# A change to a kernel

A Trainium2 kernel in Tile for eight cores. Each change is traced through the code before it is run; then its result is given, and at the end why.

## The inputs

From the reference program:

~~~python
kernel_name = 'mk_vit_tower_d2_tok_img512_r4_e273f9'
~~~

The reference program's inputs, by name, type and shape, before any split over the cores:

~~~text
x: bfloat16 [128, 2, 104, 104]
L0_tok_gamma: bfloat16 [10, 104, 104]
L0_tok_beta: bfloat16 [10, 104, 104]
L0_tok_W: bfloat16 [128, 10, 8, 8]
L0_tok_b: bfloat16 [128]
L0_attn_positions: bfloat16 [256, 128]
L0_attn_scales: bfloat16 [256]
L0_attn_values: bfloat16 [256, 128]
L0_attn_W_out: bfloat16 [128, 128]
L0_attn_b_out: bfloat16 [128]
L0_ffn_weight: bfloat16 [128, 128]
L1_ffn_router_w: bfloat16 [64, 128]
L1_ffn_bias: bfloat16 [64]
L1_ffn_shared_w_gate: bfloat16 [2, 64, 128]
L1_ffn_shared_w_up: bfloat16 [2, 64, 128]
L1_ffn_shared_w_down: bfloat16 [2, 128, 64]
L1_ffn_w_gate: bfloat16 [64, 64, 128]
L1_ffn_w_up: bfloat16 [64, 64, 128]
L1_ffn_w_down: bfloat16 [64, 128, 64]
~~~

## The kernel

This version passes the check below. Parts that the changes do not touch are left out, as marked.

~~~python
import numpy as np
import concourse.bass as bass
from concourse import mybir
FP = mybir.dt.float32
BF = mybir.dt.bfloat16
HF = mybir.dt.float16
FR = mybir.dt.float32r
AL = mybir.AluOpType
AF = mybir.ActivationFunctionType
AX = mybir.AxisListType
NB = 16
NP = 169
T = NB * NP
U = 338
NU = T // U
TT = 114
TO = (0, 112, 224)
E = 64
CAP = 4056.0
GRP = [list(range(8))]
GU = 128
LP = NB * 2 * 1352 + 2 * GU
def input_shard_spec():
    return {"x": (("core_a", "core_b", "hbm"), None, None, None)}
def kernel(tc, ins, outs):
    nc = tc.nc
    out = outs[0]
    V, S, G, PE, SY = nc.vector, nc.scalar, nc.gpsimd, nc.tensor, nc.sync
    outf = out[:, :, :].rearrange("b t d -> (b t) d")
    mask_np = np.ones((80, 117), np.float32)
    for s in range(5):
        for dy in range(8):
            m = np.ones(117, np.float32)
            if s in (1, 2) and dy >= 4:
                m[12] = 0
            if s in (3, 4) and dy < 4:
                m[0] = 0
            if s in (1, 3):
# ... lines 39 to 44 left out
    for p in range(128):
# ... lines 46 to 48 left out
        ind_np[p, 2, b] = float(q == 3)
    utr_np = (np.arange(338)[None, :] >= np.arange(TT)[:, None]).astype(np.float32)
    tri_np = np.zeros((8, 64, 8), np.float32)
    for k in range(8):
        tri_np[k, :, :k] = 1
    vv = np.ones(128) / np.sqrt(128.0)
    cen = np.eye(128) - np.outer(vv, vv)
    w_ = vv.copy()
    w_[127] -= 1.0
    rot = (np.eye(128) - 2.0 * np.outer(w_, w_) / (w_ @ w_)) @ cen
# ... lines 59 to 70 left out
    scr = nc.dram_tensor("scr", (8, LP), BF)
    gbs = nc.dram_tensor("gbs", (2, 8, 13520), BF)
    gates_d = nc.dram_tensor("gates_d", (E, T), BF)
    SC = float(1.0 / np.sqrt(512.0))
    x = ins["x"]
    with tc.sbuf_pool(name="cst", bufs=1) as C:
        man = {mybir.EngineType.PE, mybir.EngineType.Activation, mybir.EngineType.DVE, mybir.EngineType.Pool}
        pro = tc.manual_schedule()
        pro.__enter__()
        zt = C.tile([8, GU], BF, name="zt")
        V.memset(zt[:], 0.0)
        natp = tc.sbuf_pool(name="nt", bufs=2, side="right")
        NT = natp.__enter__()
        xs2 = NT.tile([128, 2, 26, 104], BF, name="xs2", tag="nat")
# ... lines 85 to 87 left out
        identf = C.tile([128, 128], FP, name="identf")
        identb = C.tile([128, 128], BF, name="identb")
        identh = C.tile([128, 128], HF, name="identh")
        cmat = C.tile([128, 128], FR, name="cmat")
        S.dma_start(out=scr[:, 0:GU], in_=zt[:])
        S.dma_start(out=scr[:, LP - GU:], in_=zt[:])
        S.dma_start(out=identf[:], in_=ident_d[:, :])
        for k, nm_ in enumerate(("L0_tok_gamma", "L0_tok_beta")):
            G.dma_start(out=gbs[k].rearrange("d (r x) -> d r x", x=104), in_=ins[nm_][:, :, :].rearrange("c (py dy) x -> dy (c py) x", dy=8))
        onesm = C.tile([128, 128], BF, name="onesm")
        V.memset(onesm[:], 1.0 / 128)
        onesf = C.tile([128, 128], FP, name="onesf")
        V.memset(onesf[:], 1.0)
        onesm1 = C.tile([1, 128], BF, name="onesm1")
        V.memset(onesm1[:], 1.0)
        eps5 = C.tile([128, 1], FP, name="eps5")
        V.memset(eps5[:], 1e-5)
        lsc = C.tile([128, 1], FP, name="lsc")
        V.memset(lsc[:], float(0.5 * np.log(SC)))
        c01 = C.tile([128, 1], FP, name="c01")
        V.memset(c01[:], 0.1)
        e7 = C.tile([128, 1], FP, name="e7")
        V.memset(e7[:], 1e-7)
        VW = C.tile([128, 2, 128], HF, name="VW")
        VWc = C.tile([128, 2, 128], HF, name="VWc")
        wq = C.tile([128, 128], BF, name="wq")
        wcs = C.tile([128, 1], FP, name="wcs")
        rwT = C.tile([128, 64], BF, name="rwT")
        rb = C.tile([128, 64], BF, name="rb")
        WG = C.tile([128, 33, 128], BF, name="WG")
        WU = C.tile([128, 33, 128], BF, name="WU")
        WD = C.tile([128, 33, 128], BF, name="WD")
        h = C.tile([128, T], FR, name="h")
        hf = h[:].bitcast(FP)
        x2 = C.tile([128, T], FP, name="x2")
        x4 = C.tile([128, T], HF, name="x4")
        triT = C.tile([64, 8], FP, name="triT")
        am = C.tile([128, NU], FP, name="am")
        ga = C.tile([128, 4], FP, name="ga")
        utr = C.tile([TT, 338], BF, name="utr")
        psum = tc.psum_pool(name="ps", bufs=2)
        PS = psum.__enter__()
        def pmid(n):
            return PS.tile([128, 512], FP, name=n, tag="b", bufs=4)
        def ppc(n):
            return PS.tile([128, 512], FP, name=n, tag="pc", bufs=3)
        def schedule(gens, order):
            for g_ in gens:
                next(g_)
            for d in order:
                next(gens[int(d, 36)], None)
            assert all(next(g_, None) is None for g_ in gens)
        work = tc.sbuf_pool(name="wk", bufs=4)
        W = work.__enter__()
        def layernorm(sl, n, cm, bias=0.0):
            yield
            pc = ppc("pc")
            PE.matmul(pc[:, 0:n], cm[:], h[:, sl], start=True, stop=True)
            rs_ = yield from variance(pc, n, bias=bias)
            return pc, rs_
        def variance(pc, n, par=False, bias=0.0):
            yield
            sq = W.tile([128, U], HF, name="sq")
            S.activation(sq[:, 0:n], pc[:, 0:n], AF.Square)
            yield
            pv = PS.tile([128, 512], FP, name="pv", tag="v", bufs=1)
            rs_ = W.tile([128, U], FP, name="rs_")
            PE.matmul(pv[:, 0:n], onesm[:], sq[:, 0:n], start=True, stop=True)
            yield
            S.activation(rs_[:, 0:n], pv[:, 0:n], AF.Ln, bias=eps5[:])
            yield
            S.activation(rs_[:, 0:n], rs_[:, 0:n], AF.Exp, scale=-0.5, bias=bias)
            return rs_
        wap = tc.sbuf_pool(name="wa", bufs=3)
        WA = wap.__enter__()
        cvp = tc.sbuf_pool(name="cv", bufs=1)
        P = cvp.__enter__()
        wn = P.tile([128, 640], BF, name="wn")
        S.dma_start(out=wn[:], in_=ins["L0_tok_W"][:, :, :, :].rearrange("e c a b -> e (c a b)"))
        ind = P.tile([128, 3, 16], FP, name="ind")
        S.dma_start(out=ind[:], in_=ind_d[:, :].rearrange("p (a b) -> p a b", a=3))
        mk = P.tile([80, 1352], BF, name="mk")
        mkt = P.tile([80, 117], BF, name="mkt")
        S.dma_start(out=mkt[:], in_=mask_d[:, :])
        cmr = P.tile([128, 128], FR, name="cmr")
        cmr32 = P.tile([128, 128], FP, name="cmr32")
        S.dma_start(out=cmr32[:], in_=rot_d[:, :])
        pn = P.tile([128, 2, 128], BF, name="pn")
        S.dma_start(out=pn[:], in_=ins["L0_attn_positions"][:, :].rearrange("(a p) d -> p a d", p=128))
        S.preload_act_table_set("natural_log_exp_and_others")
        bcol = P.tile([128, 1], BF, name="bcol")
        row = P.tile([1, 512], HF, name="row")
        gam = P.tile([80, 1352], BF, name="gam")
        bet = P.tile([80, 1352], BF, name="bet")
        xgb = [P.tile([128, 2, 1352], HF, name=f"xgb{i}") for i in range(4)]
        x1b = [P.tile([128, U], HF, name=f"x1b{i}") for i in range(3)]
        wT = P.tile([128, 8, 128], BF, name="wT")
# ... lines 185 to 189 left out
        xt = P.tile([80, NB, 1352], BF, name="xt")
        sv = scr[:, :]
        def load_xt(b0, nb, q, lo=0, hi=18):
            k = 0
            for s, (ysh, xsh) in enumerate(((0, 0), (4, -4), (4, 4), (-4, -4), (-4, 4))):
                for cc in range(2):
                    for dyd, nd in (((0, 8),) if s == 0 else ((0, 4), (4, 4))):
                        ysrc = dyd + ysh
                        base = GU + (ysrc // 8) * 104 + xsh + cc * 1352 + b0 * 2704
                        a = bass.AP(tensor=sv.tensor, offset=(ysrc % 8) * LP + base, ap=[[LP, nd], [2704, nb], [1, 1352]])
                        p0 = s * 16 + cc * 8 + dyd
                        if lo <= k < hi:
                            q.dma_start(out=xt[p0:p0 + nd, b0:b0 + nb], in_=a)
                        k += 1
        load_xt(0, 4, SY, 0, 12)
        vn = P.tile([128, 2, 128], BF, name="vn")
        SY.dma_start(out=vn[:], in_=ins["L0_attn_values"][:, :].rearrange("(a p) d -> p a d", p=128))
        won = P.tile([128, 128], BF, name="won")
# ... lines 208 to 211 left out
        load_xt(0, 4, G, 15, 18)
        for k, t_ in enumerate((gam, bet)):
            G.dma_start(out=t_[:], in_=bass.AP(tensor=gbs[:, :, :].tensor, offset=k * 108160, ap=[[1352, 10], [13520, 8], [1, 1352]]))
        posT = P.tile([128, 256], HF, name="posT")
        onesq = P.tile([128, 256], HF, name="onesq")
        vT_ = P.tile([128, 384], BF, name="vT_")
        wnv = wn[:].rearrange("e (k dx) -> e k dx", dx=8)
        pw = PS.tile([128, 1024], BF, name="pw", tag="b", bufs=4)
        for dx in range(8):
            PE.transpose(pw[0:80, dx * 128:dx * 128 + 128], wnv[:, :, dx], identb[:])
        bo = P.tile([1, 128], BF, name="bo")
        SY.dma_start(out=bo[:], in_=ins["L0_attn_b_out"][:].rearrange("(o d) -> o d", o=1))
        sc1 = P.tile([128, 256], BF, name="sc1")
# ... lines 225 to 230 left out
        wf = P.tile([128, 128], BF, name="wf")
        SY.dma_start(out=wf[:], in_=ins["L0_ffn_weight"][:, :])
        rwn = P.tile([64, 128], BF, name="rwn")
        SY.dma_start(out=rwn[:], in_=ins["L1_ffn_router_w"][:, :])
        SY.dma_start(out=rb[:], in_=ins["L1_ffn_bias"][:].rearrange("(o d) -> o d", o=1).to_broadcast([128, 64]))
        st = P.tile([128, 2, 9], FP, name="st")
        xjunk = NT.tile([128, 26, 104], BF, name="xjunk", tag="nat")
        S.activation(xs2[:, 1], xs2[:, 0], AF.Square, accum_out=st[:, 1, 0:1])
        S.activation(xjunk[:], xs2[:, 0], AF.Copy, accum_out=st[:, 0, 0:1])
        S.copy(wT[0:80].rearrange("p a b -> p (a b)"), pw[0:80, :])
        pt = PS.tile([128, 1024], BF, name="ptp", tag="b", bufs=4)
        for a in range(2):
            PE.transpose(pt[:, a * 128:a * 128 + 128], pn[:, a, :], identb[:])
        p32 = P.tile([128, 256], FP, name="p32")
        S.activation(p32[:], pt[:, 0:256], AF.Copy, scale=-2.0)
        p2 = P.tile([128, 256], FP, name="p2")
# ... lines 247 to 251 left out
        def red(i, ysl, xsl):
            V.tensor_reduce(out=st[:, :, i:i + 1], in_=xs2[:, :, ysl, xsl], axis=AX.XY, op=AL.add)
# ... lines 254 to 264 left out
        st2 = P.tile([128, 2, 4], FP, name="st2")
        rs = P.tile([128, 2, 16], FP, name="rs")
        def s_(i):
            return st[:, :, i:i + 1]
        V.tensor_tensor(out=st2[:, :, 0:1], in0=s_(1), in1=s_(2), op=AL.add)
        V.tensor_scalar(out=st2[:, :, 1:2], in0=s_(0), scalar1=5.0, scalar2=None, op0=AL.mult)
        V.scalar_tensor_tensor(out=st2[:, :, 0:1], in0=st2[:, :, 0:1], scalar=-2.0, in1=st2[:, :, 1:2], op0=AL.mult, op1=AL.add)
        V.tensor_tensor(out=s_(5), in0=s_(5), in1=s_(6), op=AL.add)
        V.scalar_tensor_tensor(out=st2[:, :, 1:2], in0=s_(3), scalar=-2.0, in1=s_(5), op0=AL.mult, op1=AL.subtract)
        V.tensor_tensor(out=s_(7), in0=s_(7), in1=s_(8), op=AL.add)
        V.scalar_tensor_tensor(out=st2[:, :, 2:3], in0=s_(4), scalar=-2.0, in1=s_(7), op0=AL.mult, op1=AL.subtract)
# ... lines 276 to 279 left out
        V.tensor_tensor(out=mk[:].rearrange("p (a b) -> p a b", a=13), in0=mkt[:, 0:13, None].to_broadcast([80, 13, 104]), in1=mkt[:, None, 13:117].to_broadcast([80, 13, 104]), op=AL.mult)
        pst = pmid("pst")
        PE.matmul(pst[:, 0:32], onesf[:], rs[:].rearrange("p a b -> p (a b)"), start=True, stop=True)
        gm = mk
        V.tensor_tensor(out=gm[:], in0=gam[:], in1=mk[:], op=AL.mult)
        mom = P.tile([128, 2, 16], FP, name="mom")
        V.tensor_scalar(out=mom[:].rearrange("p a b -> p (a b)"), in0=pst[:, 0:32], scalar1=1.0 / 108160, scalar2=None, op0=AL.mult)
        nm = P.tile([128, 16], FP, name="nm")
        rst = P.tile([128, 16], FP, name="rst")
        V.tensor_scalar(out=nm[:], in0=mom[:, 0, :], scalar1=-1.0, scalar2=None, op0=AL.mult)
        V.tensor_tensor(out=rst[:], in0=nm[:], in1=nm[:], op=AL.mult)
        V.tensor_tensor(out=rst[:], in0=mom[:, 1, :], in1=rst[:], op=AL.subtract)
        S.activation(rst[:], rst[:], AF.Ln, bias=e7[:])
        S.activation(rst[:], rst[:], AF.Exp, scale=-0.5)
        pp = ppc("pp")
        PE.matmul(pp[0:1, 0:256], onesf[:, 0:1], p2[:], start=True, stop=True)
        pq = pmid("pq")
        PE.matmul(pq[:, 0:256], cmr32[:], p32[:], start=True, stop=False)
        prow = P.tile([1, 256], FP, name="prow")
        S.activation(prow[:], pp[0:1, 0:256], AF.Copy, scale=0.25)
        hi = P.tile([1, 256], HF, name="hi")
        S.copy(hi[:], prow[:])
        lo = P.tile([1, 256], HF, name="lo")
        G.tensor_tensor(out=lo[:], in0=prow[:], in1=hi[:], op=AL.subtract)
        gv = gam[:].rearrange("p (py x) -> p py x", x=104)
        bv = bet[:].rearrange("p (py x) -> p py x", x=104)
        Wg = P.tile([128, NP], FP, name="Wg")
        Wb = P.tile([128, NP], FP, name="Wb")
        pgb = pmid("pgb")
        for dx in range(8):
            PE.matmul(pgb[:, 0:169], wT[0:80, dx, :], gv[:, :, dx::8], start=dx == 0, stop=dx == 7)
        pgb2 = pmid("pgb2")
        for dx in range(8):
            PE.matmul(pgb2[:, 0:169], wT[0:80, dx, :], bv[:, :, dx::8], start=dx == 0, stop=dx == 7)
        def mul_image(b, e_, k=None):
            c = slice(0, 1352) if k is None else slice(k * 676, k * 676 + 676)
            e_.tensor_tensor(out=xgb[b // 2 % 4][0:80, b % 2, c], in0=xt[:, b, c], in1=gm[:, c], op=AL.mult)
        nmr = P.tile([128, 16], FP, name="nmr")
        V.tensor_tensor(out=nmr[:], in0=nm[:], in1=rst[:], op=AL.mult)
        mul_image(0, V)
        mul_image(1, V)
        bf32 = P.tile([128, 1], FP, name="bf32")
        V.tensor_copy(bf32[:], bcol[:])
        V.tensor_copy(Wg[:], pgb[:, 0:169])
        V.tensor_scalar(out=Wb[:], in0=pgb2[:, 0:169], scalar1=bf32[:, 0:1], scalar2=None, op0=AL.add)
        mul_image(2, V)
        mul_image(3, V)
        wts = (("L1_ffn_w_gate", "L1_ffn_shared_w_gate", WG), ("L1_ffn_w_up", "L1_ffn_shared_w_up", WU), ("L1_ffn_w_down", "L1_ffn_shared_w_down", WD))
        nats = {}
        def load_weights(k):
            nm_, sh_, W_ = wts[k]
            nat = NT.tile([128, 33, 128], BF, name="nat", tag="nat")
            if W_ is WD:
                SY.dma_start(out=nat[:, 0:32, :].rearrange("p j (e f) -> p (j e) f", e=2), in_=ins[nm_][:, :, :].rearrange("e d f -> d e f"))
                SY.dma_start(out=nat[:, 32, :].rearrange("p (e f) -> p e f", e=2), in_=ins[sh_][:, :, :].rearrange("e d f -> d e f"))
            else:
                SY.dma_start(out=nat[:, 0:32, :], in_=ins[nm_][:, :, :].rearrange("(j e) f d -> (e f) j d", e=2))
                SY.dma_start(out=nat[:, 32, :], in_=ins[sh_][:, :, :].rearrange("e f d -> (e f) d"))
            nats[k] = nat
# ... lines 339 to 341 left out
        def prep():
# ... lines 343 to 353 left out
            pt = PS.tile([128, 1024], BF, name="ptw", tag="b", bufs=4)
# ... lines 355 to 357 left out
            yield
            S.copy(vT_[:], pt[:, 0:384])
            for a in range(2):
                yield
                pv = pmid("pvw")
                PE.matmul(pv[:, 0:128], vT_[:, a * 128:a * 128 + 128], vT_[:, 256:384], start=True, stop=False)
                PE.matmul(pv[:, 0:128], onesm1[:], bo[:], start=False, stop=True)
                yield
                S.copy(VW[:, a, :], pv[:, 0:128])
                yield
                vmean = P.tile([128, 1], FP, name=f"vmean{a}")
# ... lines 369 to 371 left out
        def prep_ffn():
            yield
            wam = P.tile([128, 1], FP, name="wam")
            V.tensor_reduce(out=wam[:], in_=wf[:], axis=AX.X, op=AL.max, apply_absolute_value=True)
            yield
            pa = pmid("pa2")
            PE.transpose(pa[0:1, 0:128], wam[:], identf[:])
            yield
            am1 = P.tile([1, 1], FP, name="am1")
            V.tensor_reduce(out=am1[:], in_=pa[0:1, 0:128], axis=AX.X, op=AL.max)
            V.tensor_scalar(out=am1[:], in0=am1[:], scalar1=1e-12, scalar2=None, op0=AL.max)
            yield
            pb = pmid("pb2")
            PE.matmul(pb[:, 0:1], onesf[0:1, :], am1[:], start=True, stop=True)
            yield
            wsr = P.tile([128, 2], FP, name="wsr")
            V.tensor_copy(wsr[:, 0:1], pb[:, 0:1])
            V.reciprocal(wsr[:, 1:2], wsr[:, 0:1])
            ws = P.tile([128, 1], FP, name="ws")
# ... lines 391 to 395 left out
            pr = PS.tile([128, 1024], BF, name="pr", tag="b", bufs=4)
# ... lines 397 to 400 left out
        def pool_images():
            for u in range(NU):
# ... lines 403 to 407 left out
                off = WA.tile([128, U], FP, name="off")
# ... lines 409 to 412 left out
                offs[u] = off
                if u >= 2 and u % 2 == 0:
                    for k in range(2):
                        yield
                        mul_image(2 * u + 1, G, k)
        def phase_a(u):
# ... lines 419 to 426 left out
            xv = xgb[u % 4][:].rearrange("p b (py x) -> p (b py) x", x=104)
            pcv = pmid("pcv")
            for dx in range(8):
                PE.matmul(pcv[:, 0:U], wT[:, dx, :], xv[:, :, dx::8], start=dx == 0, stop=dx == 7)
# ... lines 431 to 439 left out
            x1q = WA.tile([128, U], HF, name="x1q")
            G.tensor_tensor(out=x1q[:], in0=x1[:], in1=x1[:], op=AL.mult)
            yield
            pds = [pmid("pd0"), pmid("pd1")]
            dd = WA.tile([TT, 768], FP, name="dd", bufs=4)
            for k in range(3):
                o = pds[k // 2][0:TT, (k % 2) * 256:(k % 2) * 256 + 256]
                PE.matmul(o, x1[:, TO[k]:TO[k] + TT], posT[:], start=True, stop=False)
                PE.matmul(o, x1q[:, TO[k]:TO[k] + TT], onesq[:], start=False, stop=True)
            yield
            V.tensor_scalar(out=dd[:, 0:512], in0=pds[0][0:TT, :], scalar1=1e-18, scalar2=None, op0=AL.max)
            V.tensor_scalar(out=dd[:, 512:768], in0=pds[1][0:TT, 0:256], scalar1=1e-18, scalar2=None, op0=AL.max)
            yield
            S.activation(dd[:], dd[:], AF.Ln)
            yield
            S.activation(dd[:], dd[:], AF.Exp, scale=0.5)
            yield
            S.activation(dd[:], dd[:], AF.Ln, bias=c01[0:TT])
            yield
            S.activation(dd[:], dd[:], AF.Exp, scale=-1.0)
            yield
            mx = WA.tile([TT, 3], FP, name="mx")
            sm = WA.tile([TT, 3], FP, name="sm")
            for k in range(3):
                ks = slice(k * 256, k * 256 + 256)
                V.tensor_tensor_reduce(out=dd[:, ks], in0=dd[:, ks], in1=sc1[0:TT], scale=1.0, scalar=-3.0e38, op0=AL.mult, op1=AL.max, accum_out=mx[:, k:k + 1])
            yield
            V.tensor_scalar(out=mx[:], in0=mx[:], scalar1=-1.0, scalar2=None, op0=AL.mult)
            yield
            ee = WA.tile([TT, 768], HF, name="ee")
# ... lines 470 to 479 left out
            aT = WA.tile([128, 2, U], HF, name="aT")
            pt = PS.tile([128, 2, 512], HF, name="pt2", tag="b", bufs=4)
            for k in range(3):
                for a in range(2):
                    PE.transpose(pt[:, a, TO[k]:TO[k] + TT], ee[:, k * 256 + a * 128:k * 256 + a * 128 + 128], identh[0:TT, 0:TT])
            yield
            pc = ppc("pc")
            PE.matmul(pc[:, 0:U], cmat[:], h[:, sl], start=True, stop=False)
            yield
            V.tensor_copy(aT[:], pt[:, :, 0:U])
            yield
            for a in range(2):
                PE.matmul(pc[:, 0:U], VWc[:, a, :], aT[:, a, :], start=False, stop=a == 1)
            po = pmid("po0")
            for a in range(2):
                PE.matmul(po[:, 0:U], VW[:, a, :], aT[:, a, :], start=a == 0, stop=a == 1)
            yield
            V.tensor_tensor(out=h[:, sl], in0=hf[:, sl], in1=po[:, 0:U], op=AL.add)
            rs_ = yield from variance(pc, U, True)
            yield
            V.tensor_tensor(out=x2[:, sl], in0=pc[:, 0:U], in1=rs_[:], op=AL.mult)
            yield
            V.tensor_reduce(out=am[:, u:u + 1], in_=x2[:, sl], axis=AX.X, op=AL.max, apply_absolute_value=True)
        def background():
            for k in range(3):
                W_ = wts[k][2]
                for j0 in range(0, 33, 8):
# ... lines 507 to 509 left out
                    pt = PS.tile([128, 1024], BF, name="pte", tag="b", bufs=4)
# ... lines 511 to 513 left out
                    yield
                    if j0 == 32 and W_ is WD:
                        (V.tensor_scalar_mul if ev else S.mul)(W_[:, 32, :], pt[:, 0:128], 0.5)
                    else:
                        (V.tensor_copy if ev else S.copy)(W_[:, j0:j0 + n, :].rearrange("p a b -> p (a b)"), pt[:, 0:n * 128])
        with tc.manual_schedule(engines=man):
            schedule([phase_a(u) for u in range(2)] + [prep()] + [phase_a(u) for u in range(2, NU)] + [pool_images(), prep_ffn()],
                ('9222229990022122231900001110144100011221000066110867999349993933315544384003335715669900011445533466'
                 '55566311448553300045a114453aaaaa59977466611533847748aa0770004431105331156677730080448688678678871117'
                 '5551333568173338444477738433555837844458777766687446688554476665587766555768888776657888676688888'))
            ax1 = P.tile([128, 1], FP, name="ax1")
            V.tensor_reduce(out=ax1[:], in_=am[:], axis=AX.X, op=AL.max)
            ev = P.tile([128, 8, 1], FP, name="ev")
            with tc.collective(replica_groups=GRP, shared_outs=[ev[:]], sems=1) as cc:
                (recv,) = cc.sems
                cc.remote_dma_broadcast_einops(ev[:], ax1[:], remote_sem=recv, repeat="R p f -> S p R f")
                cc.wait_inc(recv, 16, acquire=[ev[:]])
            bg = background()
            for _ in range(12):
                next(bg)
            load_weights(2)
            for _ in range(2):
                next(bg)
            amc = P.tile([128, 1], FP, name="amc")
            V.tensor_reduce(out=amc[:], in_=ev[:].rearrange("p a b -> p (a b)"), axis=AX.X, op=AL.max)
            pa = pmid("pa3")
            PE.transpose(pa[0:1, 0:128], amc[:], identf[:])
            g1 = P.tile([1, 1], FP, name="g1")
            V.tensor_reduce(out=g1[:], in_=pa[0:1, 0:128], axis=AX.X, op=AL.max)
            V.tensor_scalar(out=g1[:], in0=g1[:], scalar1=1e-12, scalar2=None, op0=AL.max)
            pb = pmid("pb3")
            PE.matmul(pb[:, 0:1], onesf[0:1, :], g1[:], start=True, stop=True)
            V.tensor_copy(ga[:, 0:1], pb[:, 0:1])
            V.reciprocal(ga[:, 1:2], ga[:, 0:1])
            V.tensor_scalar(out=ga[:, 2:3], in0=ga[:, 1:2], scalar1=448.0, scalar2=None, op0=AL.mult)
            V.tensor_scalar(out=ga[:, 3:4], in0=ga[:, 0:1], scalar1=wcs[:, 0:1], scalar2=1.0 / 448.0, op0=AL.mult, op1=AL.mult)
        cvp.__exit__(None, None, None)
        wap.__exit__(None, None, None)
        rtp = tc.sbuf_pool(name="rt", bufs=1, reuse_waits="tile")
        R = rtp.__enter__()
        wbp = tc.sbuf_pool(name="wb", bufs=3, reuse_waits="tile")
        WB = wbp.__enter__()
        vT = R.tile([64, T], BF, name="vT")
        rk = R.tile([64, T], FP, name="rk")
        def phase_b(u):
            sl = slice(u * U, (u + 1) * U)
            hs = h[:, sl]
            hsf = hf[:, sl]
            yield
            xs = WB.tile([128, U], FP, name="xs")
            V.tensor_scalar(out=xs[:], in0=x2[:, sl], scalar1=ga[:, 2:3], scalar2=None, op0=AL.mult)
            xq = WB.tile([128, U], BF, name="xq")
            q_ = e4m3(nc, WB, xq[:], xs, [128, U], "x")
            for d_ in (0.42, 0.42, 0.25):
                yield
                next(q_)
            yield
            po = pmid("pof")
            PE.matmul(po[:, 0:U], wq[:], xq[:], start=True, stop=True)
            yield
            V.scalar_tensor_tensor(out=hs, in0=po[:, 0:U], scalar=ga[:, 3:4], in1=hsf, op0=AL.mult, op1=AL.add)
# ... lines 575 to 579 left out
            yield
            pc = ppc("pc")
            for b in range(2):
                PE.matmul(pc[:, b * 169:b * 169 + 169], cmat[:], h[:, u * U + b * 169:u * U + b * 169 + 169], start=b == 0, stop=False, skip_group_check=True)
            for b in range(2):
                if b:
                    yield
                for r in range(2):
                    PE.matmul(pc[:, b * 169:b * 169 + 169], xtks[u][:, b, r, :], ets[u][:, b, r, 0:169], start=False, stop=r == 1, skip_group_check=True)
            rs_ = yield from variance(pc, U)
            yield
            x4f = WB.tile([128, U], FP, name="x4f")
            V.tensor_tensor(out=x4f[:], in0=pc[:, 0:U], in1=rs_[:], op=AL.mult)
            yield
            G.tensor_copy(x4[:, sl], x4f[:])
            yield
            xlo = WB.tile([128, U], HF, name="xlo")
            G.tensor_tensor(out=xlo[:], in0=x4f[:], in1=x4[:, sl], op=AL.subtract)
            yield
            pl = pmid("pl")
            lgt = WB.tile([TT, 3, 64], FP, name="lgt")
            for k in range(3):
                PE.matmul(pl[0:TT, k * 64:k * 64 + 64], x4[:, u * U + TO[k]:u * U + TO[k] + TT], rwT[:], start=True, stop=False)
                PE.matmul(pl[0:TT, k * 64:k * 64 + 64], xlo[:, TO[k]:TO[k] + TT], rwT[:], start=False, stop=True)
            yield
            m8 = WB.tile([TT, 3, 8], FP, name="m8", bufs=8)
            V.tensor_tensor(out=lgt[:], in0=pl[0:TT, 0:192].rearrange("p (a b) -> p a b", a=3), in1=rb[0:TT, None, :].to_broadcast([TT, 3, 64]), op=AL.add)
            yield
            for k in range(3):
                V.max(m8[:, k, :], lgt[:, k, :])
            msk = WB.tile([TT, 3, 64], BF, name="msk", bufs=8)
            eg = WB.tile([TT, 6, 64], FP, name="eg", bufs=8)
            gn = WB.tile([TT, 3, 64], BF, name="gn", bufs=8)
            s6 = WB.tile([TT, 6], FP, name="s6", bufs=8)
            yield
            G.tensor_tensor(out=eg[:, 3:6], in0=lgt[:], in1=m8[:, :, 0:1].to_broadcast([TT, 3, 64]), op=AL.subtract)
            yield
            V.tensor_tensor(out=msk[:], in0=lgt[:], in1=m8[:, :, 5:6].to_broadcast([TT, 3, 64]), op=AL.is_ge)
            yield
            prk = pmid("prk")
            PE.matmul(prk[0:64, 0:U], msk[0:112, 0], utr[0:112, 0:U], start=True, stop=False)
            PE.matmul(prk[0:64, 112:U], msk[0:112, 1], utr[0:112, 0:U - 112], start=False, stop=False)
            PE.matmul(prk[0:64, 224:U], msk[:, 2], utr[:, 0:U - 224], start=False, stop=True)
            yield
            S.activation(eg[:, 0:3], eg[:, 3:6], AF.Exp)
            nexp.append(u)
            if len(nexp) == NU:
                S.preload_act_table_set("silu_and_others")
            yield
            G.tensor_tensor(out=eg[:, 3:6], in0=eg[:, 0:3], in1=msk[:], op=AL.mult)
            yield
            if u:
                S.activation(rk[:, sl], prk[0:64, 0:U], AF.Identity, bias=rk[:, u * U - 1:u * U])
            else:
                S.copy(rk[:, sl], prk[0:64, 0:U])
            yield
            V.tensor_reduce(out=s6[:], in_=eg[:], axis=AX.X, op=AL.add)
            yield
            V.scalar_tensor_tensor(out=s6[:, 3:6], in0=s6[:, 0:3], scalar=1e-9, in1=s6[:, 3:6], op0=AL.mult, op1=AL.add)
            yield
            V.reciprocal(s6[:, 3:6], s6[:, 3:6])
            yield
            G.tensor_tensor(out=gn[:], in0=eg[:, 3:6], in1=s6[:, 3:6].rearrange("p (a b) -> p a b", b=1).to_broadcast([TT, 3, 64]), op=AL.mult)
            yield
            pt = PS.tile([128, 1024], BF, name="plT", tag="b", bufs=4)
            for k in range(3):
                PE.transpose(pt[0:64, TO[k]:TO[k] + TT], gn[:, k], identb[0:TT, 0:TT])
            yield
            S.copy(vT[:, sl], pt[0:64, 0:U])
        nexp = []
        x3s = [WB.tile([128, U + 4], HF, name="x3", bufs=NU) for u in range(NU)]
        ens = [WB.tile([86, 2, 2, 172], HF, name="en", bufs=NU) for u in range(NU)]
        xtks = [WB.tile([86, 2, 2, 128], HF, name="xtk", bufs=NU) for u in range(NU)]
        ets = [WB.tile([86, 2, 2, 170], HF, name="et", bufs=NU) for u in range(NU)]
        def image(u, b):
            x3, en, xtk, et = x3s[u], ens[u][:, b], xtks[u][:, b], ets[u][:, b]
            yield
            pss = pmid("ps0")
            for k in range(2):
                o = b * 169 + k * 86
                PE.matmul(pss[0:86, k * 169:k * 169 + 169], x3[:, o:o + 86], x3[:, b * 169:b * 169 + 169], start=True, stop=True, skip_group_check=True)
            yield
            nm2 = WB.tile([86, 2], FP, name="nm2", bufs=16)
            V.tensor_reduce(out=nm2[:], in_=pss[0:86, 0:338].rearrange("p (k n) -> p k n", k=2), axis=AX.X, op=AL.max, negate=True)
            yield
            rsum = WB.tile([86, 2], FP, name="rsum", bufs=16)
            for k in range(2):
                S.activation(en[:, k, 0:169], pss[0:86, k * 169:k * 169 + 169], AF.Exp, bias=nm2[:, k:k + 1], accum_out=rsum[:, k:k + 1])
            yield
            V.reciprocal(rsum[:], rsum[:])
            yield
            G.memset(en[:, :, 169:172], 0.0)
            for k in range(2):
                G.tensor_scalar(out=en[:, k, 0:169], in0=en[:, k, 0:169], scalar1=rsum[:, k:k + 1], scalar2=1.0, op0=AL.mult, op1=AL.mult)
            yield
            ptk = PS.tile([128, 1024], HF, name="ptk", tag="b", bufs=4)
            for k in range(2):
                PE.transpose(ptk[0:86, k * 128:k * 128 + 128], x3[:, b * 169 + k * 86:b * 169 + k * 86 + 86], identh[:])
            yield
            pet = PS.tile([128, 1024], HF, name="pet", tag="b", bufs=4)
            for k, nn in ((0, 86), (1, 83)):
                for r in range(2):
                    PE.transpose(pet[0:86, r * 512 + k * 86:r * 512 + k * 86 + nn], en[0:nn, k, r * 86:r * 86 + 86], identh[0:nn, 0:nn])
            yield
            S.activation(xtk.rearrange("p a b -> p (a b)"), ptk[0:86, 0:256], AF.Copy, scale=float(SC ** -0.5))
            yield
            S.copy(et[:, :, 0:169], pet[0:86, :].rearrange("p (r n) -> p r n", r=2)[:, :, 0:169])
            if b:
                yield
                po = pmid("po1")
                for b_ in range(2):
                    for r in range(2):
                        PE.matmul(po[:, b_ * 169:b_ * 169 + 169], xtks[u][:, b_, r, :], ets[u][:, b_, r, 0:169], start=r == 0, stop=r == 1, skip_group_check=True)
                yield
                sl = slice(u * U, (u + 1) * U)
                V.tensor_tensor(out=h[:, sl], in0=hf[:, sl], in1=po[:, 0:U], op=AL.add)
        with tc.manual_schedule(engines=man):
            schedule([phase_b(u) for u in range(NU)] + [image(u, b) for u in range(NU) for b in range(2)] + [bg],
                ('0102o0oo1o200111000000323225111142223533089411222333488555993334784488888995999915ba57244dcbbaaddcc4'
                 '47773eeefff000cccaa7ccaaacaeeeee4ebbbbb666fffffdd666bf555oddddooo4hhhggg9900566iii1b66b116jjj0oooogg'
                 'gggghhhhh11000771oh6kkklll2d22jj11333ojjjiii777kkjdkiikkiklllll227mml1111nnmmm22224hh44oonnn33000055'
                 '5jj3334403mmmm22221444nnn666000fn555377766n7f1423335550410506661177n22036774344475555233166176766712'
                 '3344455541667776256531777l1125333322226l000555577777766666444444'))
        cnt = R.tile([128, 1], FP, name="cnt")
        ev2 = R.tile([128, 8, 1], FP, name="ev2")
        pre = R.tile([64, 8], FP, name="pre")
        thr = R.tile([64, 1], FP, name="thr")
        def counts():
            V.memset(cnt[:], 0.0)
            V.tensor_copy(cnt[0:64, :], rk[:, T - 1:T])
            with tc.collective(replica_groups=GRP, shared_outs=[ev2[:]], sems=1) as cc:
                (recv,) = cc.sems
                cc.remote_dma_broadcast_einops(ev2[:], cnt[:], remote_sem=recv, repeat="R p f -> S p R f")
                cc.wait_inc(recv, 16, acquire=[ev2[:]])
        def thresholds():
            V.tensor_tensor(out=pre[:], in0=ev2[0:64].rearrange("p a b -> p (a b)"), in1=triT[:], op=AL.mult)
            V.tensor_reduce(out=thr[:], in_=pre[:], axis=AX.X, op=AL.add)
            V.tensor_scalar(out=thr[:], in0=thr[:], scalar1=-1.0, scalar2=CAP, op0=AL.mult, op1=AL.add)
        gT = R.tile([64, T], BF, name="gT")
        chunks, c0 = [], 0
        for n in (400, 512, 512, 512, 512, 256):
            chunks.append((c0, n))
            c0 += n
        def gates(c):
            c0, n = chunks[c]
            V.scalar_tensor_tensor(out=gT[:, c0:c0 + n], in0=rk[:, c0:c0 + n], scalar=thr[:, 0:1], in1=vT[:, c0:c0 + n], op0=AL.is_le, op1=AL.mult)
            SY.dma_start(out=gates_d[:, c0:c0 + n], in_=gT[:, c0:c0 + n])
        wbp.__exit__(None, None, None)
        natp.__exit__(None, None, None)
        order = [32] + list(range(32))
        items = [(c, q) for c in range(len(chunks)) for q in range(33)]
        NI = len(items)
        LAG = 20
        FIRST = 5
        with tc.sbuf_pool(name="ew", bufs=4, reuse_waits="tile") as P:
            gd = gates_d[:, :]
            st_ = {}
            gbt = {}
            pos = {}
            todo = []
            def load_gates(c, q):
                c0, n = chunks[c]
                gb8 = P.tile([128, 4, 512], BF, name="gb", bufs=8)
                j = order[q]
                for e in range(2):
                    SY.dma_start(out=gb8[e * 64:e * 64 + 64, :, 0:n], in_=bass.AP(tensor=gd.tensor, offset=(2 * j + e) * T + c0, ap=[[0, 64], [2 * T, 4], [1, n]]))
                gbt[c, j // 4] = gb8
            def up(i):
                c, q = items[i]
                c0, n = chunks[c]
                j = order[q]
                ph = ppc("ph")
                pu = pmid("pu")
                PE.matmul(ph[:, 0:n], WG[:, j, :], x4[:, c0:c0 + n], start=True, stop=True)
                PE.matmul(pu[:, 0:n], WU[:, j, :], x4[:, c0:c0 + n], start=True, stop=True)
                sg = P.tile([128, 512], BF, name="sg")
                S.activation(sg[:, 0:n], ph[:, 0:n], AF.Silu)
                if i % (3 if i < LAG else 4) == 1:
                    us = P.tile([128, 512], BF, name="us")
                    S.copy(us[:, 0:n], pu[:, 0:n])
                    st_[i] = (sg, us, n)
                else:
                    st_[i] = (sg, pu, n)
            def mul(i):
                sg, u_, n = st_[i]
                hu = P.tile([128, 512], BF, name="hu", bufs=LAG + 5)
                V.tensor_tensor(out=hu[:, 0:n], in0=sg[:, 0:n], in1=u_[:, 0:n], op=AL.mult)
                st_[i] = hu
            def gate(i):
                c, q = items[i]
                n = chunks[c][1]
                j = order[q]
                hu = st_[i]
                if j < 32:
                    gb = gbt[c, j // 4][:, j % 4, :]
                    hg = P.tile([128, 512], BF, name="hg", bufs=8)
                    (G if i % 2 else V).tensor_tensor(out=hg[:, 0:n], in0=hu[:, 0:n], in1=gb[:, 0:n], op=AL.mult)
                    st_[i] = hg
            def down(i, slot):
                c, q = items[i]
                c0, n = chunks[c]
                if q == 0:
                    pos[c] = PS.tile([128, 512], FP, name="po", tag="v", bufs=1)
                po = pos[c]
                PE.matmul(po[:, 0:n], WD[:, order[q], :], st_[i][:, 0:n], start=q == 0, stop=q == 32)
                if q < 32:
                    return
                m = n // 4
                fT = P.tile([128, 512], BF, name="fT", bufs=2)
                V.tensor_tensor(out=fT[:, 0:n], in0=hf[:, c0:c0 + n], in1=po[:, 0:n], op=AL.add)
                mine = P.tile([m, 512], BF, name=f"mine{m}", bufs=2)
                ev = P.tile([m, 8, 512], BF, name=f"evo{m}", bufs=3 if m == 128 else 1)
                def tail1():
                    pt = PS.tile([128, 1024], BF, name="pt", tag="b", bufs=4)
                    for k in range(4):
                        PE.transpose(pt[0:m, k * 128:k * 128 + 128], fT[:, k:n:4], identb[:])
                    S.copy(mine[:], pt[0:m, 0:512])
                def tail2():
                    with tc.collective(replica_groups=GRP, shared_outs=[ev[:]], sems=1) as cc:
                        (recv,) = cc.sems
                        cc.remote_dma_broadcast_einops(ev[:], mine[:], remote_sem=recv, repeat="R p f -> S p R f")
                        cc.wait_inc(recv, 16, acquire=[ev[:]])
                def tail3():
                    ov = outf.rearrange("(r t) d -> r t d", r=8)[:, c0:c0 + n, :].rearrange("r (p k) d -> p r (k d)", k=4)
                    SY.dma_start(out=ov, in_=ev[:])
                todo.extend([(slot + 2, tail1), (slot + 4, tail2), (slot + 14, tail3)])
            with tc.manual_schedule():
                loads = [(c, q) for c in range(len(chunks)) for q in range(1, 33, 4)]
                nl, gt, dn, nc_ = 0, 0, 0, 0
                counts()
                hold = 0
                for i in range(NI + LAG + 30):
                    if i == FIRST:
                        thresholds()
                    while nc_ < len(chunks) and i >= max(33 * nc_ - 22, FIRST):
                        gates(nc_)
                        nc_ += 1
                    while nl < len(loads) and loads[nl][0] * 33 + loads[nl][1] <= i + 18 and loads[nl][0] < nc_:
                        load_gates(*loads[nl])
                        nl += 1
                    if i < NI:
                        up(i)
                    tgt = min(i - 2, NI - 1) if i >= NI else min(i - 2, int((i - LAG) * 1.2))
                    if 0 <= i - 1 < NI:
                        mul(i - 1)
                    k = 0
                    while gt <= tgt and (gt == 0 or k < 3):
                        gate(gt)
                        gt += 1
                        k += 1
                    while (dn < gt - 3 or (i >= NI and dn < gt)) and i >= hold:
                        down(dn, i)
                        dn += 1
                        if dn % 33 == 0:
                            hold = i + 2
                    for e in [e for e in todo if e[0] <= i]:
                        e[1]()
                        todo.remove(e)
                assert dn == NI and not todo
        rtp.__exit__(None, None, None)
        work.__exit__(None, None, None)
        psum.__exit__(None, None, None)
def quant(nc, P, dst, src, sc, shape, tag):
    xs = P.tile(shape, FP, name="qx" + tag)
    nc.vector.tensor_scalar(out=xs[:], in0=src, scalar1=sc, scalar2=448.0, op0=AL.mult, op1=AL.min)
    for _ in e4m3(nc, P, dst, xs, shape, tag):
        pass
def e4m3(nc, P, dst, xs, shape, tag):
    V = nc.vector
    K = float(2 ** 20 + 1)
    Mg = float(1.5 * 2 ** 14)
    d = P.tile(shape, FP, name="qd" + tag)
    V.scalar_tensor_tensor(out=d[:], in0=xs[:], scalar=K, in1=xs[:], op0=AL.mult, op1=AL.subtract)
    yield
    V.scalar_tensor_tensor(out=d[:], in0=xs[:], scalar=K, in1=d[:], op0=AL.mult, op1=AL.subtract)
    yield
    V.tensor_scalar(out=dst, in0=d[:], scalar1=Mg, scalar2=Mg, op0=AL.add, op1=AL.subtract)
    yield
~~~

## The check

Each version is built for the chip and then run in the instruction-level simulator with its race detector on. The run must end, and the outputs must be finite and agree with the reference within bounds. A version can fail by a data race, a semaphore race, a deadlock, NaN or inf, wrong values, a read of memory that it has not written, or a refusal by the build. The simulator fills memory that was never written with NaN and refuses most reads of bytes that still belong to an earlier tile. Tile gives a tile its slot at its first write; tiles of one tag take their slots in the order in which the code first writes them, while other ready work may be reordered; a deadlock over slots is found when the kernel is built.

## Change 1, to the kernel above

~~~diff
--- before.py
+++ after.py
@@ -131,12 +131,12 @@
             return PS.tile([128, 512], FP, name=n, tag="b", bufs=4)
         def ppc(n):
             return PS.tile([128, 512], FP, name=n, tag="pc", bufs=3)
-        def schedule(gens, order):
+        def schedule(gens, order, n=None):
             for g_ in gens:
                 next(g_)
-            for d in order:
+            for d in order[:n]:
                 next(gens[int(d, 36)], None)
-            assert all(next(g_, None) is None for g_ in gens)
+            assert n or all(next(g_, None) is None for g_ in gens)
         work = tc.sbuf_pool(name="wk", bufs=4)
         W = work.__enter__()
         def layernorm(sl, n, cm, bias=0.0):
@@ -551,6 +551,8 @@
         wap.__exit__(None, None, None)
         rtp = tc.sbuf_pool(name="rt", bufs=1, reuse_waits="tile")
         R = rtp.__enter__()
+        huq = tc.sbuf_pool(name="hq", bufs=4, reuse_waits="tile")
+        HQ = huq.__enter__()
         wbp = tc.sbuf_pool(name="wb", bufs=3, reuse_waits="tile")
         WB = wbp.__enter__()
         vT = R.tile([64, T], BF, name="vT")
@@ -608,7 +610,7 @@
             for k in range(3):
                 V.max(m8[:, k, :], lgt[:, k, :])
             msk = WB.tile([TT, 3, 64], BF, name="msk", bufs=8)
-            eg = WB.tile([TT, 6, 64], FP, name="eg", bufs=8)
+            eg = WB.tile([TT, 6, 64], FP, name="eg", bufs=7)
             gn = WB.tile([TT, 3, 64], BF, name="gn", bufs=8)
             s6 = WB.tile([TT, 6], FP, name="s6", bufs=8)
             yield
@@ -693,13 +695,14 @@
                 yield
                 sl = slice(u * U, (u + 1) * U)
                 V.tensor_tensor(out=h[:, sl], in0=hf[:, sl], in1=po[:, 0:U], op=AL.add)
-        with tc.manual_schedule(engines=man):
-            schedule([phase_b(u) for u in range(NU)] + [image(u, b) for u in range(NU) for b in range(2)] + [bg],
-                ('0102o0oo1o200111000000323225111142223533089411222333488555993334784488888995999915ba57244dcbbaaddcc4'
+        gens_b = [phase_b(u) for u in range(NU)] + [image(u, b) for u in range(NU) for b in range(2)] + [bg]
+        rest = ('0102o0oo1o200111000000323225111142223533089411222333488555993334784488888995999915ba57244dcbbaaddcc4'
                  '47773eeefff000cccaa7ccaaacaeeeee4ebbbbb666fffffdd666bf555oddddooo4hhhggg9900566iii1b66b116jjj0oooogg'
                  'gggghhhhh11000771oh6kkklll2d22jj11333ojjjiii777kkjdkiikkiklllll227mml1111nnmmm22224hh44oonnn33000055'
                  '5jj3334403mmmm22221444nnn666000fn555377766n7f1423335550410506661177n22036774344475555233166176766712'
-                 '3344455541667776256531777l1125333322226l000555577777766666444444'))
+                 '3344455541667776256531777l1125333322226l000555577777766666444444')
+        with tc.manual_schedule(engines=man):
+            schedule(gens_b, rest, 425)
         cnt = R.tile([128, 1], FP, name="cnt")
         ev2 = R.tile([128, 8, 1], FP, name="ev2")
         pre = R.tile([64, 8], FP, name="pre")
@@ -724,19 +727,51 @@
             c0, n = chunks[c]
             V.scalar_tensor_tensor(out=gT[:, c0:c0 + n], in0=rk[:, c0:c0 + n], scalar=thr[:, 0:1], in1=vT[:, c0:c0 + n], op0=AL.is_le, op1=AL.mult)
             SY.dma_start(out=gates_d[:, c0:c0 + n], in_=gT[:, c0:c0 + n])
-        wbp.__exit__(None, None, None)
-        natp.__exit__(None, None, None)
         order = [32] + list(range(32))
         items = [(c, q) for c in range(len(chunks)) for q in range(33)]
         NI = len(items)
-        LAG = 20
-        FIRST = 5
+        LAG = 18
+        FIRST = 11
+        gd = gates_d[:, :]
+        st_ = {}
+        gbt = {}
+        pos = {}
+        todo = []
+        def up(i):
+            c, q = items[i]
+            c0, n = chunks[c]
+            j = order[q]
+            ph = ppc("ph")
+            pu = pmid("pu")
+            PE.matmul(ph[:, 0:n], WG[:, j, :], x4[:, c0:c0 + n], start=True, stop=True)
+            PE.matmul(pu[:, 0:n], WU[:, j, :], x4[:, c0:c0 + n], start=True, stop=True)
+            sg = HQ.tile([128, 512], BF, name="sg")
+            S.activation(sg[:, 0:n], ph[:, 0:n], AF.Silu)
+            if i % (3 if i < LAG else 4) == 1:
+                us = HQ.tile([128, 512], BF, name="us", bufs=2)
+                S.copy(us[:, 0:n], pu[:, 0:n])
+                st_[i] = (sg, us, n)
+            else:
+                st_[i] = (sg, pu, n)
+        def mul(i):
+            sg, u_, n = st_[i]
+            hu = HQ.tile([128, 512], BF, name="hu", bufs=LAG + 5)
+            V.tensor_tensor(out=hu[:, 0:n], in0=sg[:, 0:n], in1=u_[:, 0:n], op=AL.mult)
+            st_[i] = hu
+        with tc.manual_schedule():
+            counts()
+            i0 = 0
+            for k, d in enumerate(rest[425:]):
+                if k % 4 == 1:
+                    up(i0)
+                    if i0:
+                        mul(i0 - 1)
+                    i0 += 1
+                next(gens_b[int(d, 36)], None)
+            assert all(next(g_, None) is None for g_ in gens_b)
+        wbp.__exit__(None, None, None)
+        natp.__exit__(None, None, None)
         with tc.sbuf_pool(name="ew", bufs=4, reuse_waits="tile") as P:
-            gd = gates_d[:, :]
-            st_ = {}
-            gbt = {}
-            pos = {}
-            todo = []
             def load_gates(c, q):
                 c0, n = chunks[c]
                 gb8 = P.tile([128, 4, 512], BF, name="gb", bufs=8)
@@ -744,27 +779,6 @@
                 for e in range(2):
                     SY.dma_start(out=gb8[e * 64:e * 64 + 64, :, 0:n], in_=bass.AP(tensor=gd.tensor, offset=(2 * j + e) * T + c0, ap=[[0, 64], [2 * T, 4], [1, n]]))
                 gbt[c, j // 4] = gb8
-            def up(i):
-                c, q = items[i]
-                c0, n = chunks[c]
-                j = order[q]
-                ph = ppc("ph")
-                pu = pmid("pu")
-                PE.matmul(ph[:, 0:n], WG[:, j, :], x4[:, c0:c0 + n], start=True, stop=True)
-                PE.matmul(pu[:, 0:n], WU[:, j, :], x4[:, c0:c0 + n], start=True, stop=True)
-                sg = P.tile([128, 512], BF, name="sg")
-                S.activation(sg[:, 0:n], ph[:, 0:n], AF.Silu)
-                if i % (3 if i < LAG else 4) == 1:
-                    us = P.tile([128, 512], BF, name="us")
-                    S.copy(us[:, 0:n], pu[:, 0:n])
-                    st_[i] = (sg, us, n)
-                else:
-                    st_[i] = (sg, pu, n)
-            def mul(i):
-                sg, u_, n = st_[i]
-                hu = P.tile([128, 512], BF, name="hu", bufs=LAG + 5)
-                V.tensor_tensor(out=hu[:, 0:n], in0=sg[:, 0:n], in1=u_[:, 0:n], op=AL.mult)
-                st_[i] = hu
             def gate(i):
                 c, q = items[i]
                 n = chunks[c][1]
@@ -806,9 +820,8 @@
             with tc.manual_schedule():
                 loads = [(c, q) for c in range(len(chunks)) for q in range(1, 33, 4)]
                 nl, gt, dn, nc_ = 0, 0, 0, 0
-                counts()
                 hold = 0
-                for i in range(NI + LAG + 30):
+                for i in range(i0, NI + LAG + 30):
                     if i == FIRST:
                         thresholds()
                     while nc_ < len(chunks) and i >= max(33 * nc_ - 22, FIRST):
@@ -836,6 +849,7 @@
                         e[1]()
                         todo.remove(e)
                 assert dn == NI and not todo
+        huq.__exit__(None, None, None)
         rtp.__exit__(None, None, None)
         work.__exit__(None, None, None)
         psum.__exit__(None, None, None)
~~~

### Trace

1. Hunks in order.
 - `schedule` gains `n` and then skips its draining assert.
 - A pool `hq` opens between `rt` and `wb`.
 - Tag `eg` goes from 8 slots to 7.
 - The order string is cut at 425. `counts()`, `up(0..)` and `mul(0..)` are mixed with the tail.
 - `LAG` becomes 18 and `FIRST` 11. `sg`, `us` (2 slots) and `hu` (23 slots) move to `hq`.
 - `up` and `mul` move earlier, the main loop starts at `i0`, and `hq` closes late.

2. The split. The last order line has 64 characters. With four full lines of 100 before it, position 425 falls after `3344455541667776256531777`. The tail is `l1125333322226l000555577777766666444444`, 39 steps. `k % 4 == 1` holds for k=1,5,...,37, so `up` runs for 0..9, `mul` for 0..8, and `i0` ends at 10. The main loop then starts with `up(10)` and `mul(9)`; `i == FIRST` is met at 11. No index is skipped.

3. Does `counts()` read `rk[:, T - 1:T]` before it is written? The segments of `phase_b`, counted from its end, are: 1 `vT` copy, 2 transposes, 3 `gn`, 4 second reciprocal operand `s6[:, 3:6]`, 5 `scalar_tensor_tensor` on `s6`, 6 `tensor_reduce`, 7 `rk`, 8 `eg[:, 3:6]` product, 9 `Exp`, 10 `prk`, 11 `msk`, 12 `eg[:, 3:6]` subtraction. The printed segments total 30, with lines 575 to 579 left out. Each of the digits 0, 1, 4 and 7 occurs 36 times in the order, which suggests that the hidden lines add six.
The tail holds six 7s, so segment 7 of `phase_b(7)` is the last `7` before the cut. `rk` is complete when `counts()` is issued, and that question closes. The same counts put the last `Exp` at index 22 of the last line, so the preload of `silu_and_others` precedes `up(0)`.

4. PSUM in the tail. `up` takes one `pc` slot and one `b` slot. `po1` of the last image is written at k=0 and read at k=14. The transposes `plT` at k=1, 7 and 11 are each copied out one step later. `pu0` and `pu2` end at `mul`, while `pu1` ends at `S.copy`. Around k=13, `po1`, `pu2` and `pu3` are live: three of four when slots come from the free pool. No cycle follows here.

5. Space, per partition, in bytes with 32-byte padding.
 - `cst`, printed tiles: 57696. `nt`: 2 x 10816 = 21632. `wk`: 4 x (704 + 1376) = 8320.
 - `rt`: 5408 + 10816 + 5408 + 128 = 21760.
 - `wb`: 3 x 6304 = 18912; then 768 + 3072 + 10752 + 3072 + 256 = 17920; then 5632 + 11008 + 8192 + 11008 + 1024 = 36864.
 - `hq`: (4 + 2 + 23) x 1024 = 29696.
The sum is 212800. The Trainium skill's SBUF page leaves 224 KiB minus 16 KiB, about 208 KiB. It fits by a thin margin on printed tiles; omitted lines (85 to 87, 575 to 579) could hold more, so this remains open. An eighth `eg` of 1536 bytes would not fit, which shows what the smaller count buys.

6. `eg` with 7 slots. Eight generators each take one `eg`. Its first write is segment 12, `G.tensor_tensor(out=eg[:, 3:6], in0=lgt[:], ...)`; its last read is segment 3, `G.tensor_tensor(out=gn[:], in0=eg[:, 3:6], ...)`. Is any `gn` issued before the eighth first write?
 - Generator 7: its last twelve steps are tail k=22..27, then indices 24, 23, 22, 14, 13 and 12 of the last line. Its first `eg` write is at index 12.
 - Generators 4 and 6 have ten steps in the last line, so their segment 12 lies in line four. Generator 5 is ahead of them in the `rk` chain, and 0 to 3 are further along. All seven other `eg` tiles are taken before index 12.
 - Releases: generator 1 has steps at indices 9 and 21 and then tail k=1 and k=2, so its `gn` is at index 21. Generator 0 has `000` at the end, so its `gn` is at k=15. Generators 2, 3, 4, 5, 6 and 7 each have at least four steps in the tail, so their `gn` is there too.
The earliest release is therefore index 21, nine steps after index 12.

7. Could order on the engine save it? Both instructions are on `G`. The block is `tc.manual_schedule(engines=man)`, and `man` contains `mybir.EngineType.Pool`, so the subtraction of generator 7 stays ahead of the `gn` of generator 1. The subtraction needs a slot that only a later instruction of the same queue frees. Splitting the tail into a second block does not help, since index 12 and index 21 both lie before the cut.
Eight slots met the need exactly; seven leave one tile without any. The cycle does not depend on timing or on which slot is chosen.

8. Other places, briefly. `hq` closes after `ew` and before `rt`, so pool nesting holds. `us` with 2 slots is read by `mul` one trip later, and `us` tiles come three trips apart. `hu` has 23 slots against an 18-trip lag. The bodies of `background` and `variance` are partly left out, but neither touches `eg`.

9. Weighing. The space margin is thin but fits on the printed lines. The `eg` shortage is certain on every schedule that keeps the Pool order: the eighth first write waits for a `gn` queued behind it. The forecast is a deadlock over slots, found when the kernel is built.

Verdict before the run: it deadlocks (chance of passing: 5 in 100).

### Result

The version deadlocked.

~~~text
concourse.bass_interp.DeadlockException: Deadlock detected!
Tile eg_2194 (needed by I-2220, InstTensorTensor from kernel.py::617) is waiting for a slot of tag 'eg' (without tag= or offset=, a tile's tag is its name) of pool 'wb' (bufs=7); all of that tag's slots are held by eg_1873, eg_1937, eg_1991, eg_2075, eg_2138, eg_2151, eg_2183.
If the tiles on a line above must be live at the same time, raise bufs= for their tag or give some of them another tag.
Core 0, ins I-2226, InstTensorTensor from kernel.py::631 deadlocked waiting for instruction I-2220, InstTensorTensor from kernel.py::617 to start in instruction I-2226
Core 0, ins I-2232, InstTensorTensor from kernel.py::644 deadlocked waiting for instruction I-2226, InstTensorTensor from kernel.py::631 to start in instruction I-2232
Core 0, ins I-2233, InstActivation from kernel.py::626 deadlocked waiting for instruction I-2220, InstTensorTensor from kernel.py::617 to complete in instruction I-2233
Core 0, ins I-2234, InstLoadActFuncSet from kernel.py::629 deadlocked waiting for instruction I-2233, InstActivation from kernel.py::626 to start in instruction I-2234
Core 0, ins I-2235, InstTensorTensor from kernel.py::631 deadlocked waiting for instruction I-2233, InstActivation from kernel.py::626 to complete in instruction I-2235
Core 0, ins I-2235, InstTensorTensor from kernel.py::631 deadlocked waiting for instruction I-2220, InstTensorTensor from kernel.py::617 to complete in instruction I-2235
Core 0, ins I-2235, InstTensorTensor from kernel.py::631 deadlocked waiting for instruction I-2232, InstTensorTensor from kernel.py::644 to start in instruction I-2235
Core 0, ins I-2236, InstActivation from kernel.py::634 deadlocked waiting for instruction I-2234, InstLoadActFuncSet from kernel.py::629 to start in instruction I-2236
Core 0, ins I-2246, InstTensorCopy from kernel.py::712 deadlocked waiting for instruction I-2236, InstActivation from kernel.py::634 to complete in instruction I-2246
[cut]
~~~

## Trying a fix

Steps 6 and 7 found it: `eg_2194` is generator 7's tile, whose write I-2220 (line 617) waits while seven tiles hold `bufs=7`; I-2232 (line 644), a `gn`, is queued behind it. The message is cut. The eighth slot must return; two spare `hu` slots can pay.

~~~diff
--- before.py
+++ after.py
@@ -611,5 +611,5 @@
                 V.max(m8[:, k, :], lgt[:, k, :])
             msk = WB.tile([TT, 3, 64], BF, name="msk", bufs=8)
-            eg = WB.tile([TT, 6, 64], FP, name="eg", bufs=7)
+            eg = WB.tile([TT, 6, 64], FP, name="eg", bufs=8)
             gn = WB.tile([TT, 3, 64], BF, name="gn", bufs=8)
             s6 = WB.tile([TT, 6], FP, name="s6", bufs=8)
@@ -756,5 +756,5 @@
         def mul(i):
             sg, u_, n = st_[i]
-            hu = HQ.tile([128, 512], BF, name="hu", bufs=LAG + 5)
+            hu = HQ.tile([128, 512], BF, name="hu", bufs=LAG + 3)
             V.tensor_tensor(out=hu[:, 0:n], in0=sg[:, 0:n], in1=u_[:, 0:n], op=AL.mult)
             st_[i] = hu
~~~

Eight `eg` slots serve eight generators without a release. The space sum changes by +1536 - 2048, from 212800 to 212288 bytes on printed tiles. With `LAG` 18, `hu` peaks at 19 live tiles, at trips 19 to 21, because tile 0 stays until `down(0)`; 21 slots cover that. The left-out lines may still exceed the space, and the mixed tail may hide another fault, but its printed PSUM uses stay within four slots. Chance of passing: 83 in 100.

The patched version was refused by the build.

~~~text
(Matmult: I-1475)Source Kernel "test_kernel:timed_kernel"File "kernel.py",line 585 [INTERNAL_ERROR] [NCC_IXCG864] ISA check failed - Please open a support ticket at https:/issues/new. You may also be able to obtain more information using the 'XLA_IR_DEBUG' and 'XLA_HLO_DEBUG' environment variables.
~~~

### A second try, on top of the first

The slot deadlock is gone; the build now refuses another line, so the first cause stands and its fault hid this one. I-1475, a Matmult, is line 585: `cmat[:]` on `h[:, u * U + b * 169:...]`, both `FR`, with 169 columns per instruction. The message names no failed rule, and the kernel before change 1 holds the same line and passes, so the trigger is not shown; a fault in this form, the odd length or the odd start 169, is only likely. `phase_a` issues the same product as `cmat[:]` on `h[:, sl]`, 338 columns, in one instruction. The repair needs the same sums in that form. Both halves are issued in one step, and `start=True` over `0:U` overwrites all 338 columns, as the pair does. No other printed `FR` matmul has 169 columns.

~~~diff
--- before.py
+++ after.py
@@ -582,6 +582,5 @@
             yield
             pc = ppc("pc")
-            for b in range(2):
-                PE.matmul(pc[:, b * 169:b * 169 + 169], cmat[:], h[:, u * U + b * 169:u * U + b * 169 + 169], start=b == 0, stop=False, skip_group_check=True)
+            PE.matmul(pc[:, 0:U], cmat[:], h[:, sl], start=True, stop=False, skip_group_check=True)
             for b in range(2):
                 if b:
~~~

The remaining `FR` matmul has the operands and length of the one in `phase_a`, and the per-half products still add onto bits it has set. No `yield` moves, so the 425 cut, the slot order and the space total stay. The risk is that the refusal comes from something other than the 169 columns, since the earlier kernel passed with them, or that the mixed tail hides a race not yet reached. Chance of passing: 57 in 100.

The patched version passed the check.

The run confirms both patches together; the patched version was not run on a chip. Eight `eg` slots cure the slot cycle and give up two spare `hu` slots. The single `FR` matmul cures the build refusal for the check, with the same sums; which limit the 169-column form broke is not shown. The `hu` change had no passing run of its own. The printed code shows no other place to mend.

## Why change 1 failed

A tile holds its slot from its first write to its last use; that rule comes from Tile. Eight `eg` tiles were first written on Pool before the first of them was released there, under an order that `man` keeps. Before the change, `bufs=8` gave each generator's tile its own slot.

The second fault is a build refusal. An `FR` product of `cmat` with 169 columns of `h` failed the ISA check, and the one instruction over all 338 columns passed, with the other lines as they were. So in this version the form of the instruction decides. That the odd count or the odd start is the limit is only likely, since the message names no rule and the kernel before the change passed with the 169-column form. What protected that line there is not shown.

On a chip. The build stops while the instructions are being ordered, so no program exists and nothing reaches a chip.

The trace in hindsight. Steps 6 and 7 decided it. Recounting confirms their positions, and the wait of the `cnt` copy for the `rk` write agrees with the cut at 425.

Step 8 is false in "`us` tiles come three trips apart": `3 if i < LAG else 4` makes it four later, and five from trip 16 to 21. With two slots nothing follows from that. Step 8 also says that the body of `variance` is partly left out, but it is printed whole; only `background` has lines left out. Step 6 is false in placing generator 5 ahead of generator 4 in the `rk` chain: the `rk` write of generator 5 reads the last column of generator 4's and comes at index 17, after index 8. Generator 5 also has ten steps in the last line, so its segment 12 still lies in line four and the count stands.

Step 5's thin margin rests on left-out lines. An eighth `eg` alone would give 214336 bytes, over about 208 KiB; the patched version comes to 212288 on printed tiles, and it fits. Step 3's six extra segments are inferred from the digit counts, since lines 575 to 579 are left out.

The trace did not look at the form of the `cmat` matmul in `phase_b`. The deadlock hid that refusal, and change 1 does not edit the line.

To carry over. When a tag's `bufs` is lowered under a hand-set engine order, count the tiles that are first written before the earliest last use frees one. If the first write that lacks a slot stands ahead of every freeing instruction on the same queue, or they wait for it in another way, one slot too few deadlocks. A deadlock can also hide a refusal that the build raises later.
